# A change to a kernel

A Trainium2 kernel in Tile for eight cores. Each change is traced through the code before it is run; then its result is given, and at the end why.

## The inputs

From the reference program:

~~~python
kernel_name = 'mk_flamingo_gated_d1_seqx_r4_52eeda'
~~~

The reference program's inputs, by name, type and shape, before any split over the cores:

~~~text
x: bfloat16 [16, 256, 256]
ctx_768: bfloat16 [16, 256, 192]
g_xattn: bfloat16 [1]
g_ffn: bfloat16 [1]
L0_xattn_Wv: bfloat16 [128, 256]
L0_xattn_bv: bfloat16 [128]
L0_xattn_Wt: bfloat16 [128, 192]
L0_xattn_bt: bfloat16 [128]
L0_ffn_router_w: bfloat16 [256, 16]
L0_ffn_expert_bias: bfloat16 [16]
L0_ffn_shared_w1: bfloat16 [1, 256, 1024]
L0_ffn_shared_w2: bfloat16 [1, 256, 1024]
L0_ffn_shared_w3: bfloat16 [1, 1024, 256]
L0_ffn_routed_w1: bfloat16 [16, 256, 256]
L0_ffn_routed_w2: bfloat16 [16, 256, 256]
L0_ffn_routed_w3: bfloat16 [16, 256, 256]
~~~

## The kernel

This version passes the check below.

~~~python
from concourse import mybir
import concourse.bass as bass
import concourse.dve_ops as dve_ops
from concourse.kernels.custom_comms.operand import get_peer_info
from concourse.libnrt import PhysicalAddress, logical_to_physical_core_id
A = mybir.AluOpType
F = mybir.ActivationFunctionType
f32 = mybir.dt.float32
bf = mybir.dt.bfloat16
u32 = mybir.dt.uint32
i32 = mybir.dt.int32
f16 = mybir.dt.float16
ET = mybir.EngineType
B8 = ("core_a", "core_b", "hbm")
ROUND = 1.5 * 2.0 ** 34
def input_shard_spec():
    return {"x": (B8, None, None), "ctx_768": (B8, None, None)}
def kernel(tc, ins, outs):
    nc = tc.nc
    ins = {k: (v[:] if len(v.shape) == 1 else v[tuple([slice(None)] * len(v.shape))]) for k, v in ins.items()}
    from contextlib import ExitStack
    with ExitStack() as st:
        T, AC, V, G = nc.tensor, nc.scalar, nc.vector, nc.gpsimd
        W = st.enter_context(tc.sbuf_pool(name="w", bufs=1))
        S = st.enter_context(tc.sbuf_pool(name="s", bufs=1))
        R = st.enter_context(tc.sbuf_pool(name="r", bufs=3))
        GB = st.enter_context(tc.sbuf_pool(name="gb", bufs=2))
        Pall = W.tile([128, 16, 4, 512], bf, name="Pall")
        early = Pall[:, 11:16].rearrange("p e c t -> p (e c t)")
        used = [0]
        def front_tile(shape, dt):
            n = 1
            for d_ in shape[1:]:
                n *= d_
            n2 = n * (2 if dt == f32 else 1)
            ap = early[0:shape[0], used[0]:used[0] + n2]
            used[0] += n2
            if dt == f32:
                ap = ap.bitcast(f32)
            return ap.rearrange("p (a b) -> p a b", a=shape[1]) if len(shape) == 3 else ap
        pf_ctx = tc.psum_pool(name="pf", bufs=8)
        PF = pf_ctx.__enter__()
        creg = {et: tuple(eng.to_reg(i) for i in (1, 2, 512)) for et, eng in ((ET.PE, T), (ET.Activation, AC), (ET.DVE, V))}
        st.enter_context(tc.manual_schedule(engines={ET.PE, ET.Activation, ET.DVE, ET.Pool, ET.SP}))
        xb = S.tile([128, 4, 256], bf, name="xb")
        xv = ins["x"].rearrange("b s d -> (b s) d").rearrange("(c p) d -> p c d", p=128)
        cx = front_tile([128, 4, 192], bf)
        wt = S.tile([128, 192], bf, name="wt")
        wv = S.tile([128, 256], bf, name="wv")
        gg = S.tile([128, 2], bf, name="gg")
        bvt = S.tile([128, 2], bf, name="bvt")
        eb = S.tile([128, 16], bf, name="eb")
        wr = S.tile([128, 2, 16], bf, name="wr")
        nc.sync.dma_start(out=xb[:, 0:2, :], in_=xv[:, 0:2, :])
        nc.scalar.dma_start(out=cx[:].rearrange("p (b c) d -> p b (c d)", b=2), in_=ins["ctx_768"].rearrange("b (p c) d -> p b (c d)", c=2))
        nc.sync.dma_start(out=xb[:, 2:4, :], in_=xv[:, 2:4, :])
        nc.scalar.dma_start(out=wt[:], in_=ins["L0_xattn_Wt"])
        nc.sync.dma_start(out=bvt[:, 1:2], in_=ins["L0_xattn_bt"].unsqueeze(1))
        nc.scalar.dma_start(out=wv[:], in_=ins["L0_xattn_Wv"])
        nc.sync.dma_start(out=bvt[:, 0:1], in_=ins["L0_xattn_bv"].unsqueeze(1))
        nc.sync.dma_start(out=gg[:, 0:1], in_=ins["g_xattn"].unsqueeze(0).broadcast_to([128, 1]))
        nc.sync.dma_start(out=gg[:, 1:2], in_=ins["g_ffn"].unsqueeze(0).broadcast_to([128, 1]))
        onesb = S.tile([128, 128], bf, name="onesb")
        V.memset(onesb[:], 1.0)
        ident = S.tile([128, 128], bf, name="ident")
        G.affine_select(out=ident[:], in_=onesb[:], pattern=[[-1, 128]], compare_op=A.is_equal, fill=0.0, base=0, channel_multiplier=1)
        onesf = S.tile([128, 128], f32, name="onesf")
        V.memset(onesf[:], 1.0)
        zw = S.tile([128, 512], bf, name="zw")
        V.memset(zw[:], 0.0)
        nh = S.tile([128, 4], f32, name="nh")
        V.memset(nh[:], -0.5)
        dm = S.tile([128, 1], f32, name="dm")
        AC.activation(dm[:], nh[:, 0:1], F.Silu)
        G.dma_start(out=wr[:], in_=ins["L0_ffn_router_w"].rearrange("(k p) e -> p k e", p=128))
        G.dma_start(out=eb[:], in_=ins["L0_ffn_expert_bias"].unsqueeze(0).broadcast_to([128, 16]))
        sw1 = W.tile([128, 2, 1024], bf, name="sw1")
        sw2 = W.tile([128, 2, 1024], bf, name="sw2")
        sw3 = W.tile([128, 8, 256], bf, name="sw3")
        nc.sync.dma_start(out=sw1[:], in_=ins["L0_ffn_shared_w1"][0].rearrange("(k p) h -> p k h", p=128))
        nc.sync.dma_start(out=sw2[:], in_=ins["L0_ffn_shared_w2"][0].rearrange("(k p) h -> p k h", p=128))
        nc.sync.dma_start(out=sw3[:], in_=ins["L0_ffn_shared_w3"][0].rearrange("(k p) h -> p k h", p=128))
        rw = []
        for n in ("w1", "w2", "w3"):
            t = W.tile([128, 16 * 512], bf, name=f"r{n}")
            for g in range(4):
                nc.sync.dma_start(out=t[:, g * 2048:(g + 1) * 2048].rearrange("p (e k h) -> p e k h", e=4, k=2), in_=ins[f"L0_ffn_routed_{n}"][g * 4:(g + 1) * 4].rearrange("e (k p) h -> p e k h", p=128))
            rw.append(t)
        def pf():
            return PF.tile([128, 512], f32, name="pf", tag="pf")
        def pf16():
            return pf().bitcast(bf).rearrange("p (k t) -> p k t", k=2)
        def warm(n, w=512):
            p = pf()
            for _ in range(n):
                T.matmul(p[:, 0:w], onesb[:], zw[:, 0:w], start=True, stop=True)
        warm(4)
        ysb = [S.tile([128, 2, 512], bf, name=f"ysb{i}") for i in range(3)]
        wtT = S.tile([96, 2, 128], bf, name="wtT")
        wvT = S.tile([128, 2, 128], bf, name="wvT")
        cT = front_tile([96, 2, 512], bf)
        mv1 = S.tile([128, 4, 2], f32, name="mv1")
        st1 = S.tile([128, 4, 6], f32, name="st1")
        ve1 = S.tile([128, 4], f32, name="ve1")
        rs1 = S.tile([128, 4], f32, name="rs1")
        sum2 = S.tile([128, 4], f32, name="sum2")
        ssq2 = S.tile([128, 4], f32, name="ssq2")
        m2 = S.tile([128, 4], f32, name="m2")
        mm2 = S.tile([128, 4], f32, name="mm2")
        ve2 = S.tile([128, 4], f32, name="ve2")
        rs2 = S.tile([128, 4], f32, name="rs2")
        x1 = S.tile([128, 4, 256], f32, name="x1")
        xn = front_tile([128, 4, 256], bf)
        xT = front_tile([128, 2, 512], bf)
        vT = front_tile([128, 512], bf)
        v2 = front_tile([128, 512], bf)
        tT = front_tile([128, 512], bf)
        t2 = front_tile([128, 512], bf)
        hi = S.tile([128, 4, 256], bf, name="hi")
        lo = front_tile([128, 4, 256], bf)
        hT = S.tile([128, 2, 512], bf, name="hT")
        lT = front_tile([128, 2, 512], bf)
        nq = S.tile([128, 8], f32, name="nq")
        rtv = S.tile([128, 8], f32, name="rtv")
        si = S.tile([128, 4], f32, name="si")
        ga = S.tile([128, 4], f32, name="ga")
        tg = S.tile([128, 2], f32, name="tg")
        rth = S.tile([128, 2, 4], bf, name="rth")
        bvf = S.tile([128, 2], f32, name="bvf")
        dsb = front_tile([128, 4, 256], f32)
        xc = dsb
        junk = front_tile([128, 256], bf)
        def stats(b):
            h = slice(2 * b, 2 * b + 2)
            for c in (2 * b, 2 * b + 1):
                V.bn_stats(st1[:, c, :], xb[:, c, :])
            for c in (2 * b, 2 * b + 1):
                V.bn_aggr(mv1[:, c, :], st1[:, c, :])
            V.tensor_scalar(ve1[:, h], mv1[:, h, 1], 1e-5, None, A.add)
            G.tensor_tensor(rs1[:, h], ve1[:, h], nh[:, h], A.pow)
        def norms(i0, n, pn):
            h = slice(i0, i0 + n)
            V.tensor_scalar(nq[:, h], pn, 1e-37, None, A.max)
            G.tensor_tensor(rtv[:, h], nq[:, h], nh[:, 0:n], A.pow)
        def norm_x(b):
            for c in (2 * b, 2 * b + 1):
                V.tensor_scalar(xn[:, c, :], xb[:, c, :], mv1[:, c, 0:1], rs1[:, c:c + 1], A.subtract, A.mult)
        utri = S.tile([128, 128], bf, name="utri")
        kc = S.tile([1, 16], f32, name="kc")
        iote = S.tile([128, 4, 16], u32, name="iote")
        iot1 = S.tile([128, 512], f16, name="iot1")
        ebh = S.tile([128, 16], f32, name="ebh")
        iot8 = S.tile([128, 8, 8], f32, name="iot8")
        tok1 = S.tile([128, 2, 4], f32, name="tok1")
        stats(0)
        stats(1)
        G.memset(ysb[0][:], 0.0)
        pcs = {}
        def tcx(b):
            pcs[b] = pf16()
            for k in range(2):
                for i in range(2):
                    T.transpose(pcs[b][0:96, k, i * 128:(i + 1) * 128], cx[:, 2 * b + i, k * 96:(k + 1) * 96], ident[:])
        def cT_evac(b):
            bs = slice(b * 256, b * 256 + 256)
            AC.copy(cT[:, :, bs].rearrange("q k (p i) -> q k p i", i=2), pcs[b][0:96, :, 0:256].rearrange("q k (i p) -> q k p i", i=2))
        tcx(0)
        cT_evac(0)
        pw = pf().bitcast(bf)
        for k in range(2):
            T.transpose(pw[0:96, k * 128:(k + 1) * 128], wt[:, k * 96:(k + 1) * 96], ident[:])
        tcx(1)
        pw2 = pf().bitcast(bf)
        for k in range(2):
            T.transpose(pw2[:, k * 128:(k + 1) * 128], wv[:, k * 128:(k + 1) * 128], ident[:])
        norm_x(0)
        V.tensor_copy(bvf[:], bvt[:])
        AC.copy(wtT[:].rearrange("p k h -> p (k h)"), pw[0:96, 0:256])
        cT_evac(1)
        AC.copy(wvT[:].rearrange("p k h -> p (k h)"), pw2[:, 0:256])
        AC.activation(tg[:], gg[:], F.Tanh)
        def tmm(b):
            bs = slice(b * 256, b * 256 + 256)
            p = pf()[:, 0:256]
            for k in range(2):
                T.matmul(p, wtT[:, k, :], cT[:, k, bs], start=(k == 0), stop=(k == 1))
            AC.activation(t2[:, bs], p, F.Square, bias=bvf[:, 1:2])
            AC.activation(tT[:, bs], p, F.Identity, bias=bvf[:, 1:2])
        def norm(s_, b, i0):
            p = pf()[:, 0:2]
            for i in range(2):
                c = 2 * b + i
                T.matmul(p[:, i:i + 1], s_[:, c * 128:(c + 1) * 128], onesb[:, 0:1], start=True, stop=True)
            norms(i0, 2, p)
        def tnorm(b):
            norm(t2, b, 2 * b)
        def vnorm(b):
            norm(v2, b, 4 + 2 * b)
        prts = {}
        def rt_split(b):
            o = slice(2 * b, 2 * b + 2)
            V.tensor_copy(rth[:, 0, o], rtv[:, o])
            V.tensor_tensor(rth[:, 1, o], rtv[:, o], rth[:, 0, o], A.subtract)
            prts[b] = pf()[:, 0:256]
            for i_ in range(2):
                c = 2 * b + i_
                for i in range(2):
                    T.matmul(prts[b][:, i_ * 128:(i_ + 1) * 128], rth[:, i, c:c + 1].broadcast_to([128, 128]), ident[:], start=(i == 0), stop=(i == 1))
        pxs = {}
        def tx(b):
            pxs[b] = pf16()
            for i in range(2):
                for k in range(2):
                    T.transpose(pxs[b][:, k, i * 128:(i + 1) * 128], xn[:, 2 * b + i, k * 128:(k + 1) * 128], ident[:])
        pvs = {}
        def pv_(b):
            bs = slice(b * 256, b * 256 + 256)
            pvs[b] = pf()[:, 0:256]
            for k in range(2):
                T.matmul(pvs[b], wvT[:, k, :], xT[:, k, bs], start=(k == 0), stop=(k == 1))
            AC.activation(v2[:, bs], pvs[b], F.Square, bias=bvf[:, 0:1])
        def vT_evac(b):
            V.tensor_scalar(vT[:, b * 256:b * 256 + 256], pvs[b], bvf[:, 0:1], None, A.add)
        def dots(b):
            p = pf()
            for i in range(2):
                c = 2 * b + i
                T.matmul(p[:, i * 256:(i + 1) * 256], vT[:, c * 128:(c + 1) * 128], tT[:, b * 256:(b + 1) * 256], start=True, stop=True)
            AC.copy(dsb[:, 2 * b:2 * b + 2, :].rearrange("p c t -> p (c t)"), p[:])
        def xT_evac(b):
            V.tensor_copy(xT[:, :, b * 256:b * 256 + 256], pxs[b][:, :, 0:256])
        def scales(b):
            o = slice(2 * b, 2 * b + 2)
            h = slice(4 + 2 * b, 6 + 2 * b)
            V.scalar_tensor_tensor(si[:, o], nq[:, h], 1e8, rtv[:, h], A.mult, A.mult)
            V.tensor_scalar(ga[:, o], rtv[:, h], tg[:, 0:1], None, A.mult)
        def u_(c):
            b = c // 2
            V.scalar_tensor_tensor(dsb[:, c, :], prts[b], si[:, c:c + 1], dsb[:, c, :], A.min, A.mult)
        def x1_(c):
            V.scalar_tensor_tensor(x1[:, c, :], dsb[:, c, :], ga[:, c:c + 1], xb[:, c, :], A.mult, A.add, accum_out=sum2[:, c:c + 1])
            AC.activation(junk[:], x1[:, c, :], F.Square, accum_out=ssq2[:, c:c + 1])
        tx(0)
        tmm(0)
        xT_evac(0)
        norm_x(1)
        pv_(0)
        tx(1)
        tnorm(0)
        xT_evac(1)
        tmm(1)
        vT_evac(0)
        vnorm(0)
        tnorm(1)
        dots(0)
        rt_split(0)
        pv_(1)
        scales(0)
        u_(0)
        u_(1)
        vT_evac(1)
        vnorm(1)
        dots(1)
        rt_split(1)
        x1_(0)
        x1_(1)
        scales(1)
        G.affine_select(out=utri[:], in_=onesb[:], pattern=[[1, 128]], compare_op=A.is_ge, fill=0.0, base=0, channel_multiplier=-1)
        G.tensor_scalar(ebh[:], eb[:], 0.5, None, A.add)
        G.iota(iote[:], pattern=[[0, 4], [1, 16]], base=0, channel_multiplier=0)
        G.iota(kc[:], pattern=[[-2048, 16]], base=30720, channel_multiplier=0, allow_small_or_imprecise_dtypes=True)
        G.iota(iot1[:], pattern=[[1, 512]], base=1, channel_multiplier=0, allow_small_or_imprecise_dtypes=True)
        def lnstat(b):
            o = slice(2 * b, 2 * b + 2)
            V.scalar_tensor_tensor(mm2[:, o], sum2[:, o], -1.0 / 65536, sum2[:, o], A.mult, A.mult)
            V.tensor_scalar(m2[:, o], sum2[:, o], -1.0 / 256, None, A.mult)
            V.scalar_tensor_tensor(ve2[:, o], ssq2[:, o], 1.0 / 256, mm2[:, o], A.mult, A.add)
            V.tensor_scalar(ve2[:, o], ve2[:, o], 0.0, 1e-5, A.max, A.add)
            G.tensor_tensor(rs2[:, o], ve2[:, o], nh[:, o], A.pow)
            for c in (2 * b, 2 * b + 1):
                if b:
                    V.tensor_scalar(xc[:, c, :], x1[:, c, :], m2[:, c:c + 1], None, A.add)
                else:
                    AC.activation(xc[:, c, :], x1[:, c, :], F.Identity, bias=m2[:, c:c + 1])
        def hi_(c, eng):
            if eng is AC:
                AC.activation(hi[:, c, :], xc[:, c, :], F.Copy, scale=rs2[:, c:c + 1])
            else:
                V.tensor_scalar(hi[:, c, :], xc[:, c, :], rs2[:, c:c + 1], None, A.mult)
        def lo_(c, eng=V):
            if eng is V:
                V.scalar_tensor_tensor(lo[:, c, :], xc[:, c, :], rs2[:, c:c + 1], hi[:, c, :], A.mult, A.subtract)
            else:
                AC.activation(xc[:, c, :], xc[:, c, :], F.Copy, scale=rs2[:, c:c + 1])
                G.tensor_tensor(lo[:, c, :], xc[:, c, :], hi[:, c, :], A.subtract)
        def tr(s_, b):
            p = pf16()
            for i in range(2):
                for k in range(2):
                    T.transpose(p[:, k, i * 128:(i + 1) * 128], s_[:, 2 * b + i, k * 128:(k + 1) * 128], ident[:])
            return p
        def ev(eng, d, p, b):
            bs = slice(b * 256, b * 256 + 256)
            (eng.copy if eng is AC else eng.tensor_copy)(d[:, :, bs], p[:, :, 0:256])
        u_(2)
        u_(3)
        warm(10)
        lnstat(0)
        x1_(2)
        x1_(3)
        hi_(0, AC)
        hi_(1, V)
        ph0 = tr(hi, 0)
        lnstat(1)
        lo_(0, G)
        lo_(1, G)
        for t in ysb[1:]:
            G.memset(t[:], 0.0)
        ev(V, hT, ph0, 0)
        sh, sp = {}, {}
        def up_half(m, b):
            bs = slice(b * 256, b * 256 + 256)
            if m not in sp:
                sp[m] = (pf(), pf())
            for p, w in zip(sp[m], (sw1, sw2)):
                for k in range(2):
                    T.matmul(p[:, bs], w[:, k, m * 128:(m + 1) * 128], hT[:, k, bs], start=(k == 0), stop=(k == 1), skip_group_check=True)
        def glu(m, p1, p2):
            s = R.tile([128, 512], bf, name="s")
            AC.activation(s[:], p1, F.Silu)
            h = GB.tile([128, 512], bf, name=f"h{m}", bufs=1)
            c2 = R.tile([128, 512], bf, name="c2")
            AC.copy(c2[:], p2)
            G.tensor_tensor(h[:], s[:], c2[:], A.mult)
            sh[m] = h
        up_half(0, 0)
        hi_(2, AC)
        hi_(3, V)
        ph1 = tr(hi, 1)
        lo_(2)
        lo_(3)
        ev(V, hT, ph1, 1)
        def router(i, s_):
            for c in range(4):
                for k in range(2):
                    T.matmul(plog[:, c * 16:(c + 1) * 16], s_[:, k, c * 128:(c + 1) * 128], wr[:, k, :], start=(i == 0 and c == 0 and k == 0), stop=(i == 1 and k == 1), skip_group_check=True)
        plog = pf()[:, 0:64]
        pls = [tr(lo, 0)]
        up_half(1, 0)
        router(0, hT)
        pls.append(tr(lo, 1))
        ev(AC, lT, pls[0], 0)
        ev(V, lT, pls[1], 1)
        up_half(0, 1)
        th = S.tile([128, 4, 16], f32, name="th")
        router(1, lT)
        AC.activation(th[:].rearrange("p c e -> p (c e)"), plog, F.Tanh, scale=0.5)
        up_half(1, 1)
        glu(0, sp[0][0], sp[0][1])
        glu(1, sp[1][0], sp[1][1])
        G.iota(iot8[:], pattern=[[0, 8], [128, 8]], base=0, channel_multiplier=0, allow_small_or_imprecise_dtypes=True)
        G.iota(tok1[:], pattern=[[0, 2], [128, 4]], base=1, channel_multiplier=1, allow_small_or_imprecise_dtypes=True)
        for b in range(2):
            up_half(2, b)
        glu(2, *sp[2])
        up_half(3, 0)
        ss = S.tile([128, 4, 16], f32, name="ss")
        V.scalar_tensor_tensor(ss[:], th[:], 0.5, ebh[:].unsqueeze(1).broadcast_to([128, 4, 16]), A.mult, A.add)
        mx = S.tile([128, 4, 8], f32, name="mx")
        ix = S.tile([128, 4, 8], u32, name="ix")
        for c in range(4):
            V.max(mx[:, c, :], ss[:, c, :])
        for c in range(4):
            V.max_index(ix[:, c, :], mx[:, c, :], ss[:, c, :])
        ek = S.tile([128, 2, 4, 16], bf, name="ek")
        for k in range(2):
            V.tensor_tensor(ek[:, k], iote[:], ix[:, :, k:k + 1].broadcast_to([128, 4, 16]), A.is_equal)
        mk = S.tile([128, 4, 16], bf, name="mk")
        V.tensor_tensor(mk[:], ek[:, 0], ek[:, 1], A.add)
        mkf = mk[:].rearrange("p c e -> p (c e)")
        prk = pf()
        T.matmul(prk[:, 0:64], utri[:], mkf, start=True, stop=False, skip_group_check=True)
        for c in range(3):
            n = 3 - c
            T.matmul(prk[:, (c + 1) * 16:64].rearrange("p (n e) -> p n e", n=n), onesb[:], mk[:, c:c + 1, :].broadcast_to([128, n, 16]), start=False, stop=False, skip_group_check=True)
        for c in range(4):
            T.matmul(prk[:, 64:80], onesb[:], mk[:, c, :], start=False, stop=(c == 3), skip_group_check=True)
        key = S.tile([1, 2, 16], f32, name="key")
        mx8 = S.tile([1, 2, 8], f32, name="mx8")
        nn = S.tile([1, 2, 16], i32, name="nn")
        ne = S.tile([1, 2, 16], i32, name="ne")
        ef = S.tile([1, 2, 8], f32, name="ef")
        def slots(g):
            V.max(mx8[:, g, :], key[:, g, :])
            V.tensor_scalar(ef[:, g, :], mx8[:, g, :], ROUND, ROUND, A.add, A.subtract)
            V.tensor_tensor(nn[:, g, 0:8], mx8[:, g, :], ef[:, g, :], A.subtract)
            V.tensor_scalar(nn[:, g, 8:16], nn[:, g, 0:8], 256.0, None, A.min)
        def indices(g):
            V.tensor_scalar(ne[:, g, 0:8], ef[:, g, :], -1.0 / 2048, 15.0, A.mult, A.add)
            V.tensor_scalar(ne[:, g, 8:16], ef[:, g, :], -0.25, 7680.0, A.mult, A.add)
        V.scalar_tensor_tensor(key[:, 1, :], prk[0:1, 64:80], 1.0, kc[:], A.min, A.mult)
        V.scalar_tensor_tensor(key[:, 0, :], prk[0:1, 64:80], 1.0, key[:, 1, :], A.max, A.add)
        slots(0)
        indices(0)
        rk1 = S.tile([128, 4, 16], f32, name="rk1")
        V.tensor_tensor(rk1[:], prk[:, 0:64].rearrange("p (c e) -> p c e", c=4), mk[:], A.mult)
        def load(t, et, lo_, hi_):
            return nc.values_load_multi_w_load_instructions(t, engines=[et], min_val=lo_, max_val=hi_, skip_runtime_bounds_check_because="the counts are clamped and sum to two per token")[1]
        ex, ew = {}, {}
        def shapes(et, eng, g=0):
            one, two, half = creg[et]
            v = load(nn[0:1, g, 0:8 if et == ET.Activation else 16], et, 1, 512)
            for j in range(0, 8, 4):
                eng.move_shape([eng.shape_register(j + i) for i in range(4)], [[(one, v[j + i]), (one, one), (one, one), (one, one)] for i in range(4)])
                if et != ET.Activation:
                    eng.move_shape([eng.shape_register(16 + j + i) for i in range(4)], [[(one, v[8 + j + i]), (one, one), (one, one), (one, one)] for i in range(4)])
                if j == 0:
                    yield
            if et == ET.Activation:
                for j in range(0, 8, 4):
                    eng.move_shape([eng.shape_register(16 + j + i) for i in range(4)], [[(one, v[j + i]), (half, two), (one, one), (one, one)] for i in range(4)])
            yield
        def n1(eng, ap, e):
            return ap.shape_from_register(eng.shape_register(e % 8 if e < 16 else 16 + e % 8))
        def nd(eng, ap, e):
            return ap.shape_from_register(eng.shape_register(16 + e % 8))
        def select(e):
            for c in range(4):
                r = e if c > 1 else 16 + e
                V.tensor_scalar(n1(V, Pall[:, e, c, :], r), n1(V, iot1[:], r), rk1[:].rearrange("p c e -> p (c e)")[:, bass.ds(ex[e] + c * 16, 1)], None, A.is_equal)
        list(shapes(ET.DVE, V))
        ex.update(enumerate(load(ne[0:1, 0, 0:8], ET.DVE, 0, 15)))
        select(0)
        select(1)
        nf = S.tile([128, 16], f32, name="nf")
        V.tensor_copy(nf[:], prk[:, 64:80])
        inc = S.tile([128, 16], f32, name="inc")
        V.tensor_tensor_scan(inc[:], onesf[:, 0:16], nf[:], 0.0, A.mult, A.add)
        off = S.tile([128, 16], f32, name="off")
        V.tensor_tensor(off[:], inc[:], nf[:], A.subtract)
        inc8 = S.tile([1, 2, 8], f32, name="inc8")
        offi = S.tile([1, 2, 8], i32, name="offi")
        alli = S.tile([1, 1], i32, name="alli")
        def offsets(g):
            V.tensor_tensor_scan(inc8[:, g, :], onesf[0:1, 0:8], nn[:, g, 0:8], inc8[:, 0, 7:8] if g else 0.0, A.mult, A.add)
            V.tensor_tensor(offi[:, g, :], inc8[:, g, :], nn[:, g, 0:8], A.subtract)
        offsets(0)
        V.tensor_copy(alli[:], inc8[:, 0, 7:8])
        sc = S.tile([128, 4, 16], f32, name="sc")
        G.tensor_scalar(sc[:], th[:], 0.5, 0.5, A.mult, A.add)
        q = S.tile([128, 4, 16], f32, name="q")
        V.tensor_tensor(q[:], rk1[:], off[:].unsqueeze(1).broadcast_to([128, 4, 16]), A.add)
        pq = S.tile([128, 2, 2, 4, 16], f32, name="pq")
        for i, z in enumerate((q, sc)):
            for k in range(2):
                V.tensor_tensor(pq[:, i, k], ek[:, k], z[:], A.mult)
        pg = S.tile([128, 2, 8], f32, name="pg")
        V.tensor_reduce(pg[:].rearrange("p a (k c) -> p a k c", k=2), pq[:], mybir.AxisListType.X, A.add)
        select(2)
        pi = S.tile([128, 8], i32, name="pi")
        V.tensor_scalar(pi[:], pg[:, 0, :], -1.0, None, A.add)
        ri = S.tile([128, 8], i32, name="ri")
        V.tensor_scalar(ri[:], pi[:], 127, None, A.bitwise_and)
        rf = S.tile([128, 8], f32, name="rf")
        V.tensor_scalar(rf[:], ri[:], 1.0, None, A.add)
        tf = S.tile([128, 8], f32, name="tf")
        V.tensor_tensor(tf[:], pg[:, 0, :], rf[:], A.subtract)
        At = S.tile([128, 8, 8], f16, name="At")
        V.tensor_tensor(At[:], iot8[:], tf[:].unsqueeze(2).broadcast_to([128, 8, 8]), A.is_equal)
        select(3)
        select(4)
        Am = S.tile([128, 8, 2, 8], f16, name="Am")
        Bm = S.tile([128, 8, 128], f16, name="Bm")
        def meta_a():
            G.tensor_tensor(Am[:, :, 0, :], At[:], tok1[:].rearrange("p k c -> p (k c)").unsqueeze(2).broadcast_to([128, 8, 8]), A.mult)
            G.tensor_tensor(Am[:, :, 1, :], At[:], pg[:, 1, :].unsqueeze(2).broadcast_to([128, 8, 8]), A.mult)
        def meta_b(*js):
            for i in js:
                G.tensor_scalar(Bm[:, i, :], iot1[:, 0:128], rf[:, i:i + 1], None, A.is_equal)
        ycomp = W.tile([128, 2, 1568], bf, name="ycomp")
        Gj = Pall[:, 2:4].rearrange("p a c t -> p (a c) t")
        yj = Pall[:, 0].rearrange("p c (h t) -> p (c h) t", h=2)
        me = S.tile([128, 2, 8], f32, name="me")
        xgs, hs = {}, {}
        def gather(e):
            p = pu()
            for k in range(2):
                for c in (3, 2, 1, 0):
                    r = e if c > 1 else 16 + e
                    T.matmul(n1(T, p[:, k, :], r), hi[:, c, k * 128:(k + 1) * 128], n1(T, Pall[:, e, c, :], r), start=(c == 3), stop=(c == 0), skip_group_check=True)
            xg = Pall[:, e, 0:2, :]
            AC.activation(nd(AC, xg, e), nd(AC, p[:], e), F.Copy)
            xgs[e] = xg
        def up(e, w):
            p = pu()
            for m in range(2):
                for k in range(2):
                    T.matmul(n1(T, p[:, m, :], e), w[:, bass.ds(ew[e] + (k * 256 + m * 128), 128)], n1(T, xgs[e][:, k, :], e), start=(k == 0), stop=(k == 1))
            return p
        def hidden_silu(e):
            p = up(e, rw[0])
            s = GB.tile([128, 2, 512], bf, name="sg")
            AC.activation(nd(AC, s[:], e), nd(AC, p[:], e), F.Silu)
            return s
        def hidden_mul(e, s):
            p = up(e, rw[1])
            h = GB.tile([128, 2, 512], bf, name="hg")
            for m in range(2):
                V.custom_op(dve_ops.TENSOR_TENSOR_REDUCE, out=n1(V, h[:, m, :], e), in0=n1(V, p[:, m, :], e), in1=n1(V, s[:, m, :], e), s1=1.0)
            hs[e] = h
        def down(e):
            h = hs.pop(e)
            p = pu()
            for d in range(2):
                for m in range(2):
                    T.matmul(n1(T, p[:, d, :], e), rw[2][:, bass.ds(ew[e] + (m * 256 + d * 128), 128)], n1(T, h[:, m, :], e), start=(m == 0), stop=(m == 1))
            y = ysb[e % 3]
            AC.activation(nd(AC, y[:], e), nd(AC, p[:], e), F.Copy)
            return y
        def place(e, y):
            V.tensor_copy(ycomp[:, :, bass.ds(offs[e], 512)] if e else ycomp[:, :, 0:512], y[:])
        outs_todo = list(range(8))
        def out_mm():
            shared_out(outs_todo.pop(0))
        up_half(3, 1)
        glu(3, *sp[3])
        pf_ctx.__exit__(None, None, None)
        PU = st.enter_context(tc.psum_pool(name="pu", bufs=4, reuse_waits="tile"))
        def pu():
            return PU.tile([128, 2, 512], f32, name="pu", tag="pu")
        accu = pu()
        acc = [accu[:, i, :].rearrange("p (c d) -> p c d", c=2) for i in range(2)]
        def shared(m):
            p = pu()
            for i, w in enumerate((sw1, sw2)):
                for k in range(2):
                    T.matmul(p[:, i, :], w[:, k, m * 128:(m + 1) * 128], hT[:, k, :], start=(k == 0), stop=(k == 1))
            glu(m, p[:, 0, :], p[:, 1, :])
        def shared_out(m):
            for c in range(3):
                T.matmul(acc[c // 2][:, c % 2, :], sh[m][:, c * 128:(c + 1) * 128], sw3[:, m, :], start=(m == 0 and c % 2 == 0), stop=(m == 7), skip_group_check=True)
        def shared_last(*ms):
            for m in ms:
                T.matmul(o3, sh[m][:, 384:512], sw3[:, m, :], start=(m == 0), stop=False, skip_group_check=True)
        list(shapes(ET.Activation, AC))
        shared(4)
        list(shapes(ET.PE, T))
        gather(0)
        shared(5)
        out_mm()
        out_mm()
        gather(1)
        ew.update(enumerate(load(ne[0:1, 0, 8:16], ET.PE, 0, 7680)))
        offs = list(load(offi[0:1, 0, :], ET.DVE, 0, 1031))
        todo = list(range(5, 8))
        for e in range(8):
            s = hidden_silu(e)
            if e:
                y = down(e - 1)
            hidden_mul(e, s)
            if e == 7:
                o3 = pu()[:, 0, 0:256]
                shared_last(0, 1)
            if e < 2:
                shared(6 + e)
                if not e:
                    meta_a()
                    meta_b(*range(8))
            if e == 2:
                pmu = pu()
                for i in range(8):
                    T.matmul(pmu[:, 0, 0:16], Bm[:, i, :], Am[:, i].rearrange("p a t -> p (a t)"), start=(i == 0), stop=(i == 7))
                V.tensor_copy(me[:].rearrange("p a t -> p (a t)"), pmu[:, 0, 0:16])
                for j in range(4):
                    G.tensor_scalar(Gj[:, j, :], iot1[:], me[:, 0, j:j + 1], me[:, 1, j:j + 1], A.is_equal, A.mult)
            if e < 3:
                out_mm()
                out_mm()
            for f_ in todo[:6]:
                select(f_)
            del todo[:6]
            if e:
                place(e - 1, y)
            if e + 2 < 8:
                gather(e + 2)
            if e == 2:
                for cs in (slice(0, 2), slice(2, 3)):
                    V.scalar_tensor_tensor(x1[:, cs, :], acc[cs.start // 2][:, 0:cs.stop - cs.start, :], tg[:, 1:2], x1[:, cs, :], A.mult, A.add)
            if 3 <= e < 7:
                j = e + 1
                V.tensor_scalar(Gj[:, j, :], iot1[:], me[:, 0, j:j + 1], me[:, 1, j:j + 1], A.is_equal, A.mult)
        y = down(7)
        shared_last(2, 3, 4, 5, 6, 7)
        place(7, y)
        mine = Pall[:, 1, 0:2, :].rearrange("p c (h t) -> p (c h) t", h=2)
        def yt(b):
            p = pu()[:, 0, :].bitcast(bf)
            for i in range(2):
                for d in range(2):
                    j = 2 * b + i
                    T.transpose(p[:, i * 256 + d * 128:i * 256 + d * 128 + 128], ycomp[:, d, j * 128:(j + 1) * 128], ident[:])
            dst = yj[:, 2 * b:2 * b + 2, :].rearrange("p j d -> p (j d)")
            if b % 2:
                V.tensor_copy(dst, p[:, 0:512])
            else:
                AC.copy(dst, p[:, 0:512])
        def part(o, c, b):
            for j in (2 * b, 2 * b + 1):
                T.matmul(o, Gj[:, j, c * 128:(c + 1) * 128], yj[:, j, :], start=(j == 0 and c < 3), stop=(j == 7), skip_group_check=True)
        for b in range(4):
            yt(b)
        for c in range(4):
            o = pu()[:, 0, 0:256] if c < 3 else o3
            for b in range(4):
                part(o, c, b)
            V.scalar_tensor_tensor(mine[:, c, :], o, tg[:, 1:2], x1[:, c, :], A.mult, A.add)
        every = W.tile([128, 4, 8, 256], bf, name="every")
        ov = outs[0].rearrange("b s d -> (b s) d").rearrange("(r c p) d -> c p r d", r=8, p=128)
        with tc.collective(replica_groups=[list(range(8))], shared_outs=[every[:]], sems=4) as cc:
            for arm in tc.SwitchCoreId([ET.Pool, ET.SP, ET.Activation], n=256):
                r = arm.logical % 8
                chip = [PhysicalAddress.from_phys(int(logical_to_physical_core_id(arm.logical - r + i, arm.node_id_4)), node_id=arm.node_id_4) for i in range(8)]
                root = chip[0]
                peers = [get_peer_info(p, root) for p in chip]
                if r:
                    for c in range(4):
                        cc.remote_dma(every[:, c, r, :], mine[:, c, :], remote_sem=cc.sems[c], pid=root.pnc, routing_id=root.rid, dma_engine_mask=peers[r].peer_dma_mask)
                else:
                    cc.wait_entry_barrier(synchronizes=[every[:]])
                    total = sum(bin(p.peer_dma_mask).count("1") for p in peers[1:])
                    for c in range(4):
                        nc.scalar.dma_start(out=ov[c][:, 0], in_=mine[:, c, :])
                    for c in range(4):
                        cc.wait_inc(cc.sems[c], total, acquire=[every[:, c]])
                        nc.sync.dma_start(out=ov[c][:, 1:8], in_=every[:, c, 1:8])
~~~

## The check

Each version is built for the chip and then run in the instruction-level simulator with its race detector on. The run must end, and the outputs must be finite and agree with the reference within bounds. A version can fail by a data race, a semaphore race, a deadlock, NaN or inf, wrong values, a read of memory that it has not written, or a refusal by the build. The simulator fills memory that was never written with NaN and refuses most reads of bytes that still belong to an earlier tile. Tile gives a tile its slot at its first write; tiles of one tag take their slots in the order in which the code first writes them, while other ready work may be reordered; a deadlock over slots is found when the kernel is built.

## Change 1, to the kernel above

~~~diff
--- before.py
+++ after.py
@@ -592,6 +592,22 @@
         y = down(7)
         shared_last(2, 3, 4, 5, 6, 7)
         place(7, y)
+        more = nc.values_load(alli[0:1, 0:1], engines=[ET.PE, ET.Activation, ET.DVE], min_val=0, max_val=1032, skip_runtime_bounds_check_because="the counts are clamped and sum to two per token")
+        with tc.If(more < 1024):
+            V.match_replace(out=key[:, 1, :], in_to_replace=mx8[:, 0, :], in_values=key[:, 0, :], imm_value=0.0)
+            slots(1)
+            indices(1)
+            offsets(1)
+            for et, eng in ((ET.PE, T), (ET.Activation, AC), (ET.DVE, V)):
+                list(shapes(et, eng, 1))
+            ex.update((8 + i, v) for i, v in enumerate(load(ne[0:1, 1, 0:8], ET.DVE, 0, 15)))
+            ew.update((8 + i, v) for i, v in enumerate(load(ne[0:1, 1, 8:16], ET.PE, 0, 7680)))
+            offs += load(offi[0:1, 1, :], ET.DVE, 0, 1032)
+            for e in range(8, 16):
+                select(e)
+                gather(e)
+                hidden_mul(e, hidden_silu(e))
+                place(e, down(e))
         mine = Pall[:, 1, 0:2, :].rearrange("p c (h t) -> p (c h) t", h=2)
         def yt(b):
             p = pu()[:, 0, :].bitcast(bf)
~~~

### Trace

1. The diff has one hunk, placed between `place(7, y)` and `mine = ...`.
   - It loads `alli` into PE, Activation and DVE registers and opens `tc.If(more < 1024)`.
   - It writes `key[:, 1]` by `match_replace`, then group 1 of `mx8`, `ef`, `nn`, `ne`, `inc8` and `offi`.
   - It rewrites shape registers 0..7 and 16..23 on three engines and extends `ex`, `ew` and `offs`.
   - For e = 8..15 it touches `Pall[:, 8:16]`, tags `pu`, `sg` and `hg`, `ysb[e % 3]` and `ycomp`.

2. Is the condition right? `V.tensor_copy(alli[:], inc8[:, 0, 7:8])` writes it early, from the scan over `nn[:, 0, 0:8]`. An unused expert has key max(0,1) + 0 = 1, so `ef` = 0 and `nn` = 1. With k used experts (k ≤ 8), the sum is 1024 + (8 - k), between 1024 and 1031, so the branch is skipped. With nine or more used, the first eight sum below 1024 and the branch is taken. The bounds 0 and 1032 hold.

3. Does `match_replace` leave the correct keys? A used expert's key is count + 30720 - 2048e. With count ≤ 512 these are distinct and descend with e. `mx8[:, 0]` holds the top eight of `key[:, 0]`. `key[:, 0]` is written once, before `slots(0)`, and not altered afterwards. When the branch is taken all eight replaced keys are unique used ones, so ties cannot arise. The eight left are ≥ 1 and beat the replaced 0.0, so `V.max` returns exactly them. Input and output are different rows of `key`, all on partition 0, and the SBUF operands share a quadrant.

4. Group 1 values: `ROUND` = 1.5·2^34 has an fp32 spacing of 2048, so `ef` is the expert part. `ne[:, 1, 0:8]` = 15 - ef/2048, which lies in 0..15. `ne[:, 1, 8:16]` = 7680 - ef/4, a multiple of 512 up to 7680. The largest weight access is 7680 + 256 + 128 + 128 = 8192, the exact width of `rw`. An unused expert in group 1 becomes expert 15 with one column. It sorts last, so it lands at or after position 1024, or repeats a harmless first column there.

5. Offsets: `offsets(1)` seeds the scan with `inc8[:, 0, 7:8]`, written by `offsets(0)`. The slot sum is at most 1024 + 7, so every offset is below 1032. `place` writes 512 columns from there: 1032 + 512 = 1544, under the 1568 of `ycomp`. `offs` is a Python list from `list(load(...))`, so `offs +=` extends it to 16 entries and `offs[8]` is the first new one.

6. Shape registers: could e ≥ 8 address the wrong one? `n1` with r = e = 8 gives 8 % 8 = 0. With r = 16 + 8 = 24 it gives 16 + 0 = 16. For e = 15 these are 7 and 23. `nd` gives 16 + e % 8. `shapes(et, eng, 1)` loads `nn[0:1, g, ...]` with g = 1 on each engine and `list` drains the generator. Group 0's last users, `down(7)` on PE and its Activation copy, stand earlier in those engines' programs, and nothing after the block calls `n1` or `nd`. How the sequencer latches a shape register the Trainium skill does not say; the printed order puts every old use ahead of the rewrite.

7. Are the `Pall` slots 8..15 safe? Slots 11..15 hold `early`, with `cx`, `xT`, `dsb`, `lo` and `lT` among its views. Their last reads, the router's of `lT` the latest, are all long before. They are views of the same tile, so the overlap is tracked. Later live data are `Gj` in slots 2 and 3, `yj` in slot 0 and `mine` in slot 1, none of which is in 8..15.
   - Trip e = 8: `select(8)` writes n columns for c = 2, 3 and min(n, 256) for c = 0, 1. `gather(8)` reads the same extents.
   - Its Activation copy then overwrites `Pall[:, 8, 0:2]`, after the matmuls that read it.
   - Trips 11 and 15 have the same form.

8. PSUM: `pu` has four slots of two banks, 8 banks in all. `accu` is last read at e == 2. `o3` was first written at e == 7 and stays live past the block, so three slots remain. Each trip uses four tiles in sequence: gather, up, up, down. At hidden_silu's `up`, the gather tile is only awaiting its Activation read. Each tile's reader precedes the next dependent matmul, so a slot always frees. Could strict rotation meet `o3`'s slot? The existing tail already allocates `down(7)`, four `yt` tiles and three `o` tiles while `o3` lives, which fixed rotation over four slots could not survive; slots come from the free pool.

9. Does the block disturb `o3`'s open accumulation? `shared_last` set `start` at m = 0, and `part` for c = 3 continues with no start. `first_mm` clears only its own bank, and body tiles sit in other banks, so the bits of `o3` survive whether or not the branch runs.

10. `sg` and `hg` have two buffers and each trip uses one of each, fully consumed by `down(e)` in that trip. `ysb[8 % 3]` = `ysb[2]`, last read by `place(5)`, so no live y is overwritten. Columns beyond the count are zero or older finite values, and the next place covers them. Position 1024 onward is not read by `yt`.

11. Engines: the body issues only on PE, Activation and DVE, exactly those holding `more`. No Pool instruction reads PSUM. `yt` and `part` read `ycomp` and `Gj` afterwards. Register counts cannot be totalled from the printed lines. The group 1 loads repeat the sizes of group 0, whose `ex`, `ew` and `offs` values have had their last use.

12. Weighing: no certain fault is found. With at most eight used experts the branch is skipped and the result is the former one; with more it fills the missing columns correctly. The riskiest new access is the shape register rewrite and reuse for e ≥ 8, closed by `e % 8` in `n1` and `nd` with group 0's users all ahead of it. Remaining doubt is the build's treatment of the conditional block, such as register pressure. The forecast is a pass.

Verdict before the run: it passes the check (chance of passing: 84 in 100).

### Result

The version deadlocked.

~~~text
concourse.bass_interp.DeadlockException: Deadlock detected!
Tile pu_1287 (needed by I-1127, BassTileConditionalBlock from kernel.py::596) is waiting for a slot of tag 'pu' (without tag= or offset=, a tile's tag is its name) of pool 'pu' (bufs=4); only 1 of that tag's slots is held (by pu_1105), but this control-flow block can't start until as many are free as its body uses.
If the tiles on a line above must be live at the same time, raise bufs= for their tag or give some of them another tag.
Core 0, ins I-1572, InstMatmult from kernel.py::617 deadlocked waiting for instruction I-1570, InstTensorCopy from kernel.py::521 to complete in instruction I-1572
Core 0, ins I-1572, InstMatmult from kernel.py::617 deadlocked waiting for instruction I-1565, InstMatmult from kernel.py::516 to start in instruction I-1572
Core 0, ins I-1572, InstMatmult from kernel.py::617 deadlocked waiting for instruction I-1127, BassTileConditionalBlock from kernel.py::596 to start in instruction I-1572
Core 0, ins I-1573, InstMatmult from kernel.py::617 deadlocked waiting for instruction I-1570, InstTensorCopy from kernel.py::521 to complete in instruction I-1573
Core 0, ins I-1573, InstMatmult from kernel.py::617 deadlocked waiting for instruction I-1565, InstMatmult from kernel.py::516 to start in instruction I-1573
Core 0, ins I-1573, InstMatmult from kernel.py::617 deadlocked waiting for instruction I-1572, InstMatmult from kernel.py::617 to start in instruction I-1573
Core 0, ins I-1574, InstMatmult from kernel.py::617 deadlocked waiting for instruction I-1572, InstMatmult from kernel.py::617 to start in instruction I-1574
Core 0, ins I-1574, InstMatmult from kernel.py::617 deadlocked waiting for instruction I-1573, In
~~~

## Trying a fix

The message says that the conditional block at line 596, needed by tile `pu_1287`, cannot start: tag `pu` has four slots, one is held by `pu_1105`, and the block wants as many free as its body uses. Each trip takes four `pu()` tiles (gather, two `up`, `down`), and with one slot held the three others are not enough, so the body's need is all four. The holder is `o3`: first written at e == 7 by `shared_last(0, 1)`, last read by `V.scalar_tensor_tensor` behind `part` for c = 3, after the block. The transpose in `yt`, line 617, waits for the block's `place` copy, line 521; the rest is cut. Step 8 let three rotating slots serve the block. `with tc.If(more < 1024):` set this off. A repair must leave no `pu` tile live across the block; all eight banks are taken, so `o3` must start after it.

~~~diff
--- before.py
+++ after.py
@@ -559,7 +559,4 @@
                 y = down(e - 1)
             hidden_mul(e, s)
-            if e == 7:
-                o3 = pu()[:, 0, 0:256]
-                shared_last(0, 1)
             if e < 2:
                 shared(6 + e)
@@ -591,5 +588,4 @@
                 V.tensor_scalar(Gj[:, j, :], iot1[:], me[:, 0, j:j + 1], me[:, 1, j:j + 1], A.is_equal, A.mult)
         y = down(7)
-        shared_last(2, 3, 4, 5, 6, 7)
         place(7, y)
         more = nc.values_load(alli[0:1, 0:1], engines=[ET.PE, ET.Activation, ET.DVE], min_val=0, max_val=1032, skip_runtime_bounds_check_because="the counts are clamped and sum to two per token")
@@ -609,4 +605,6 @@
                 hidden_mul(e, hidden_silu(e))
                 place(e, down(e))
+        o3 = pu()[:, 0, 0:256]
+        shared_last(0, 1, 2, 3, 4, 5, 6, 7)
         mine = Pall[:, 1, 0:2, :].rearrange("p c (h t) -> p (c h) t", h=2)
         def yt(b):
~~~

With `o3` first written after the block, every earlier `pu` tile has had its last read, so all four slots can be free when the block starts. The two slots each of `sg` and `hg` are free as well. The sum keeps its order, with `start` at m = 0, and the tail still runs `yt` and `part` in three slots beside `o3`. The `h` tiles merely live longer, one slot each. Register pressure inside the block remains the main doubt. Chance of passing: 84 in 100.

The patched version passed the check.

The run confirms that starting `o3` after the block frees the build. It does not test any edited stretch alone, and the patched version was not run on a chip. The patch cures the fault. It moves the `shared_last` matmuls, which stood in the last trip and after `down(7)`, to behind the block. The paragraph before the patch turns one relation round: in the message, tile `pu_1287` is needed by the block. Its "so `o3` must start after it" is too strong: `o3` could also be read out before the block, as `acc` is at `e == 2`, or the body's need could be cut.

## Why change 1 failed

The deciding rule comes from the message: a control-flow block "can't start until as many are free as its body uses". The message does not print that number, but one of four slots was held and the three others were not enough, so the body's need is all four. A slot that a tile not used in the body, such as `o3`, holds across the block cannot count towards that need, because its release stands behind the block. Before the change the same tail was safe: `down(7)`, `yt` and `part` stood outside any `tc.If`, so each tile asked for one slot and could take it as soon as an earlier tile's last read had passed.

On a chip. The build stops while the instructions are being ordered, so no program exists and nothing reaches a chip.

The trace in hindsight. Step 8 went wrong. It rightly counted that "three slots remain", but then concluded "so a slot always frees", treating the body as straight-line code whose slots are recycled trip by trip. It never asked what a conditional block must hold before it starts, and its comparison with the existing tail does not carry over.

Step 12 looked for build trouble in register pressure instead. The patched version passed with the group 1 loads unchanged, so registers were not the obstacle.

To carry over. When code that allocates pool tiles stands in a Tile `If` or another control-flow block, count the slots of each tag that its body uses and add those held by tiles live across the block that the body does not use; the sum must fit `bufs`, because such tiles still hold their slots when the block is to start.
